# A change to a kernel

A Trainium2 kernel in raw Bass. Each change is traced through the code before it is run; then its result is given, and at the end why.

## The inputs

From the reference program:

~~~python
kernel_name = 'mk_xattn_ffn_d2_seqx_r8_2bdd24'
~~~

The reference program's inputs, by name, type and shape:

~~~text
x: float32 [4, 256, 256]
ctx_1024: float32 [4, 256, 128]
mask_BxS2_bf1: bool [4, 256]
L0_xattn_Wq: float32 [256, 2048]
L0_xattn_Wk: float32 [128, 1024]
L0_xattn_Wv: float32 [128, 1024]
L0_xattn_Wo: float32 [2048, 256]
L0_ffn_gate_w: float32 [8, 256]
L0_ffn_w_gate: float32 [8, 256, 176]
L0_ffn_w_up: float32 [8, 256, 176]
L0_ffn_w_down: float32 [8, 176, 256]
L0_ffn_shgate_w: float32 [256]
L0_ffn_shw_gate: float32 [256, 352]
L0_ffn_shw_up: float32 [256, 352]
L0_ffn_shw_down: float32 [352, 256]
L1_xattn_in_proj_w: float32 [256, 128]
L1_xattn_conv_w: float32 [256, 1, 4]
L1_xattn_conv_b: float32 [256]
L1_xattn_x_proj_w: float32 [40, 256]
L1_xattn_dt_proj_w: float32 [256, 8]
L1_xattn_dt_proj_b: float32 [256]
L1_xattn_A_log: float32 [256, 16]
L1_xattn_D: float32 [256]
L1_ffn_gate_w: float32 [256, 768]
L1_ffn_up_w: float32 [256, 768]
L1_ffn_down_w: float32 [768, 256]
L1_ffn_gate_scale: float32 [768]
L1_ffn_up_scale: float32 [768]
L1_ffn_down_scale: float32 [256]
~~~

## The kernel

This version passes the check below. Parts that the changes do not touch are left out, as marked.

~~~python
from contextlib import ExitStack
import concourse.bass as bass
from concourse import mybir
F32 = mybir.dt.float32
F32R = mybir.dt.float32r
U8 = mybir.dt.uint8
I32 = mybir.dt.int32
ALU = mybir.AluOpType
ACT = mybir.ActivationFunctionType
AX = mybir.AxisListType
P = 128
B, T, D = 4, 256, 256
C = 128
H, G = 16, 8
TT = T // P
DB = D // P
E, HE, HS = 8, 176, 352
J0 = -(-(E * HE + HS) // P)
HID1 = 768
J1 = HID1 // P
NS, RANK, TAPS = 16, 8, 4
ET = 2
PAIR = 2 * T
UNITS = B * G
# ... lines 25 to 31 stand in the diff
LOG1P = [0.9999999705406568, -0.49999501516786626, 0.3331927134249427, -0.2484436989243044, 0.19111431080478863,
         -0.13674769705383674, 0.07836166801762622, -0.02958850739253811, 0.005253457797007794]
SMALL = [
    ("ident", P), ("in_w", ET * P), ("xp_w", ET * P), ("dt_w", ET * P), ("a_log", ET * NS),
    ("conv_w", ET * TAPS), ("conv_b", ET), ("dt_b", ET), ("d_skip", ET), ("g_scale", J1),
    ("u_scale", J1), ("route_w", DB * 10), ("lower", E * E), ("sel", NS),
]
SMALL_AT = {}
SMALL_COLS = 0
for _name, _n in SMALL:
    SMALL_AT[_name] = (SMALL_COLS, SMALL_COLS + _n)
# ... lines 43 to 66 stand in the diff
            steps.append(("T", i - 1))
        if 2 <= i <= UNITS + 1:
            steps.append(("V", i - 2))
        if i < UNITS:
            steps.append(("N", i))
        if i >= 3:
            steps.append(("O", i - 3))
            if (i - 3) % G == G - 1:
                steps.append(("res", (i - 3) // G))
# ... lines 76 to 117 stand in the diff
    with stack:
        def sb(name, shape, dt=F32):
            return stack.enter_context(nc.sbuf_tensor(name, shape, dt))
        def sem(name):
            return stack.enter_context(nc.semaphore(name))
        xs = sb("xs", [P, B * TT, D])
        cn = [sb(f"cn_{s}", [P, B * TT, C], F32R) for s in ("hi", "lo")]
        ct = [sb(f"ct_{s}", [P, B * T], F32R) for s in ("hi", "lo")]
# ... lines 126 to 129 left out
        nw = [sb(f"nw_{s}", [P, G * 512], F32R) for s in ("hi", "lo")]
        xnt = [sb(f"xnt_{s}", [P, DB, B * T], F32R) for s in ("hi", "lo")]
        qt = [sb(f"qt_{s}", [P, 2, 512], F32R) for s in ("hi", "lo")]
        prob = sb("prob", [P, 4, 512])
        pt = [sb(f"pt_{s}", [P, TT, 2, T], F32R) for s in ("hi", "lo")]
        ot = [sb(f"ot_{s}", [P, 2, 512], F32R) for s in ("hi", "lo")]
# ... lines 136 to 151 left out
        xc = front[:, 0:2, :]
        bb = front[:, 0:2, :]
        uu = front[:, 2:4, :]
        da = front[:, 2:4, :]
        dtt = sb("dtt", [P, ET, 512])
        dtu = sb("dtu", [P, ET, 512])
# ... lines 158 to 163 left out
        lg = sb("lg", [P, 4, 10])
# ... lines 165 to 174 left out
        in_split = [sb(f"in_split_{s}", [P, ET * P], F32R)[:, :] for s in ("hi", "lo")]
        q1c = cmp_[:, :]
        bank = [stack.enter_context(nc.psum_tensor(f"bank{i}", [P, 512], F32)) for i in range(8)]
        misc = bank[7]
        def small_(name):
            a, b = SMALL_AT[name]
            return sm[:, a:b]
        ident = small_("ident")
        in_w, xp_w = small_("in_w"), small_("xp_w")
# ... lines 184 to 194 stand in the diff
        out_done = sem("out_done")
        a_chain, v_chain, g_const, q1_added = sem("a_chain"), sem("v_chain"), sem("g_const"), sem("q1_added")
        misc_filled, misc_done = sem("misc_filled"), sem("misc_done")
# ... lines 198 to 200 left out
        mv_ready, rstd_ready = sem("mv_ready"), sem("rstd_ready")
        xn_ready, xt_hi = sem("xn_ready"), sem("xt_hi")
        q_filled, q_hi, q_lo = sem("q_filled"), sem("q_hi"), sem("q_lo")
# ... lines 204 to 206 left out
        v_filled, o_hi, o_lo, o_summed = (sem(n) for n in ("v_filled", "o_hi", "o_lo", "o_summed"))
        res_done = sem("res_done")
        mbias_ready = sem("mbias_ready")
        pre_tanh, pre_u, pre_bc_hi, pre_dtl, pre_na, pre_e, dt_ready, dtu_ready = (
            sem(n) for n in ("pre_tanh", "pre_u", "pre_bc_hi", "pre_dtl", "pre_na", "pre_e", "dt_ready", "dtu_ready"))
        a_exp, sel_ready = sem("a_exp"), sem("sel_ready")
        b_ready, da_ready, dbu_ready, scanned, hc_ready, y_added = (
            sem(n) for n in ("b_ready", "da_ready", "dbu_ready", "scanned", "hc_ready", "y_added"))
        yg_norm, yg_tanh, yg_ready = sem("yg_norm"), sem("yg_tanh"), sem("yg_ready")
        lg_ready, lg_exp, cm_ready, ct_hi = (sem(n) for n in ("lg_ready", "lg_exp", "cm_ready", "ct_hi"))
        w_hi, w_lo = sem("w_hi"), sem("w_lo")
        q1_scale, q1_round, w1_ready = sem("q1_scale"), sem("q1_round"), sem("w1_ready")
        g_filled, u_filled, c_filled = sem("g_filled"), sem("u_filled"), sem("c_filled")
        h_tanh, h_g, h_u, h_c, h_hi, h_lo = (sem(n) for n in ("h_tanh", "h_g", "h_u", "h_c", "h_hi", "h_lo"))
# ... lines 221 to 236 stand in the diff
        def _(sp):
            sp.dma_start(xs[:, 0:TT, :], x.rearrange("(n p) d -> p n d", p=P)[:, 0:TT, :]).then_inc(x_in, 16)
            sp.dma_start(sm[:, :], small).then_inc(small_in, 16)
            sp.dma_start(prob[:, 0:2, :].rearrange("p a n -> p (a n)"), ctx_t).then_inc(ctx_in, 16)
            sp.dma_start(prob[:, 2:4, :].rearrange("p a n -> p (a n)").rearrange("p (n c) -> p n c", c=C),
# ... lines 242 to 244 left out
            sp.dma_start(xs[:, TT:, :], x.rearrange("(n p) d -> p n d", p=P)[:, TT:, :]).then_inc(x_in, 16)
            sp.dma_start(mask_sb[:, :], mask.unsqueeze(0).to_broadcast([P, B * T])).then_inc(mask_in, 16)
            sp.dma_start(dscale[:, :], down_scale.unsqueeze(0).to_broadcast([P, D])).then_inc(dsc_in, 16)
# ... lines 248 to 250 left out
            for n, (kind, a) in enumerate(ffn_loads):
                if n == 0:
                    sp.wait_ge(n_filled, G)
# ... lines 254 to 264 left out
        def _(pe):
            def three(bank_ap, a, b, start, stop, skip=False):
                terms = [(a[0], b[0])]
                if b[1] is not None:
                    terms.append((a[0], b[1]))
                if a[1] is not None:
                    terms.append((a[1], b[0]))
                for n, (l, r) in enumerate(terms):
                    last = nc.tensor.matmul(bank_ap, l, r, start=start and n == 0, stop=stop and n == len(terms) - 1,
                                            skip_group_check=skip)
                return last
            def take_misc(key):
                if use[key]:
                    pe.wait_ge(misc_done, use[key])
            def fold(g):
                pe.wait_ge(fold_in[g % 2], 16 * (g // 2 + 1))
                wq = stage_fold[:, g % 2, 0:512]
# ... lines 282 to 286 left out
                for h in range(2):
                    for d in range(DB):
                        last = nc.tensor.matmul(bank[2 + g % 2][:, (h * DB + d) * P:(h * DB + d + 1) * P],
                                                wq[:, h * D + d * P:h * D + (d + 1) * P], wk, start=True, stop=True)
                last.then_inc(m_filled, 1)
                if g >= 2:
                    pe.wait_ge(n_lo, g - 1)
# ... lines 294 to 299 stand in the diff
                    for t in range(TT):
# ... lines 301 to 319 stand in the diff
                for e in range(ET):
                    last = nc.tensor.matmul(misc[:, :], xp_w[:, e * P:(e + 1) * P], uu[:, e, :], start=e == 0, stop=e == ET - 1)
                last.then_inc(misc_filled, 1)
                pe.wait_ge(pre_dtl, p + 1)
                for e in range(ET):
                    take_misc(("dt", p, e))
                    nc.tensor.matmul(misc[:, :], dt_w[:, e * P:(e + 1) * P], dtl[:, :], start=True, stop=True).then_inc(misc_filled, 1)
            def scan_b(v):
                take_misc(("B", v))
                nc.tensor.matmul(misc[:, :], sel[0:64, v % NS, :], bc[0:64, :], start=True, stop=True).then_inc(misc_filled, 1)
            def scan_c(v):
                take_misc(("C", v))
                nc.tensor.matmul(misc[:, :], sel[64:128, v % NS, :], bc[64:128, :], start=True, stop=True).then_inc(misc_filled, 1)
            def q_part(u):
                b, g = divmod(u, G)
                pe.wait_ge(misc_done, use[("ln", (0, b))] + 1)
# ... lines 336 to 345 left out
            def r_part(u):
# ... lines 347 to 349 left out
            def s_part(u):
# ... lines 351 to 360 left out
            def t_part(u):
# ... lines 362 to 372 left out
            def v_part(u):
# ... lines 374 to 381 left out
            def o_part(u):
# ... lines 383 to 386 left out
                for t in range(TT):
                    for h in range(2):
                        last = three(bank[0][:, t * D:(t + 1) * D],
                                     [w[:, u % 2, h * T + t * P:h * T + (t + 1) * P] for w in ot],
# ... lines 391 to 397 stand in the diff
                    at = p * PAIR + t * P
                    for d in range(DB):
# ... lines 400 to 405 stand in the diff
                    last = nc.tensor.transpose(misc[0:64, t * P:(t + 1) * P], cm[:, t, :], ident)
                last.then_inc(misc_filled, 1)
            def g_part(m):
                k, j = ITEMS[m]
                p = k % 2
                if k < 2:
                    pe.wait_ge(w_lo, j + 1)
                    ws = [w[j % WSLOTS] for w in wslot]
                    pe.wait_ge(misc_done, use[("ln", (1, 2 * p + 1))] + 1)
                else:
                    pe.wait_ge(w1_ready, j + 1)
                    ws = [w1slot[j], None]
                    pe.wait_ge(misc_done, use[("ln", (3, 2 * p + 1))] + 1)
# ... lines 419 to 436 left out
            def d_part(m):
                k, j = ITEMS[m]
                pe.wait_ge(h_lo, m + 1)
                down = 2 * DB * P
                if k < 2:
                    ws = [w[j % WSLOTS][:, down:down + D] for w in wslot]
                else:
                    ws = [w1slot[j][:, down:down + D], None]
                if j == 0:
                    if k >= 2:
                        pe.wait_ge(acc_done, k - 1)
                    elif k == 1:
                        pe.wait_ge(o_lo, UNITS)
                    else:
                        pe.wait_ge(res_done, B)
                        pe.wait_ge(q_lo, UNITS)
                banks = acc_banks(k)
# ... lines 454 to 463 stand in the diff
                    for e in range(ET):
# ... lines 465 to 471 stand in the diff
        @block.scalar
        def _(act):
            def copy(dst, src, scale=1.0):
                return nc.scalar.activation(dst, src, ACT.Copy, scale=scale)
            def misc_ready(key):
                act.wait_ge(misc_filled, use[key] + 1)
            def ctx(_):
                act.wait_ge(ctx_in, 32)
                copy(ct[0][:, :], prob[:, 0:2, :].rearrange("p a n -> p (a n)"))
                copy(cn[0][:, :, :].rearrange("p n c -> p (n c)"),
                     prob[:, 2:4, :].rearrange("p a n -> p (a n)")).then_inc(ctx_hi, 1)
                act.wait_ge(small_in, 16)
# ... lines 484 to 486 left out
            def fold(g):
                act.wait_ge(m_filled, g + 1)
                copy(mw[0][:, g * 512:(g + 1) * 512], bank[2 + g % 2][:, :]).then_inc(m_hi, 1)
                act.wait_ge(n_filled, g + 1)
                copy(nw[0][:, g * 512:(g + 1) * 512], bank[4 + g % 2][:, :]).then_inc(n_hi, 1)
            def ln(arg):
                kind, b = arg
                if kind == 1:
                    act.wait_ge(q_filled, G * (b + 1))
                elif kind == 3:
                    act.wait_ge(u_filled, LAST[b // 2] + 1)
                misc_ready(("ln", arg))
                copy(xnt[0][:, :, b * T:(b + 1) * T], misc[:, :].rearrange("p (d t) -> p d t", d=DB)).then_inc(xt_hi, 1)
            def link(ins):
                chain[0] += 1
# ... lines 502 to 511 stand in the diff
                copy(dtl[:, :], misc[0:RANK, :], 0.5).then_inc(pre_dtl, 1)
                for e in range(ET):
                    act.wait_ge(pre_u, 2 * p + 2)
                    nc.scalar.activation(ys[:, e, p * PAIR:(p + 1) * PAIR], uu[:, e, :], ACT.Copy, scale=dhalf[:, e:e + 1])
                for e in range(ET):
                    misc_ready(("dt", p, e))
                    nc.scalar.activation(xc[:, e, :], misc[:, :], ACT.Identity, bias=dt_b[:, e:e + 1]).then_inc(misc_done, 1)
                act.wait_ge(misc_done, use[("dt", p, 1)] + 1)
                link(nc.scalar.activation(dtt[:, :, :], xc[:, :, :], ACT.Abs))
                nc.scalar.activation(dtt[:, :, :], dtt[:, :, :], ACT.Exp, scale=-1.0)
                nc.scalar.activation(xc[:, :, :], xc[:, :, :], ACT.Relu).then_inc(pre_e, 1)
            def scan_b(v):
                p, n = divmod(v, NS)
                misc_ready(("B", v))
                if n >= 2:
                    act.wait_ge(dbu_ready, 2 * (v - 1))
# ... lines 528 to 530 left out
                for e in range(ET):
                    if n:
                        act.wait_ge(scanned, 2 * v - 1 + e)
                    nc.scalar.activation(da[:, e, :].rearrange("p (b l) -> p b l", b=2)[:, :, 1:T],
                                         dtt[:, e, :].rearrange("p (b l) -> p b l", b=2)[:, :, 1:T], ACT.Exp,
                                         scale=acoef[:, e, n:n + 1]).then_inc(da_ready, 1)
            def q_part(u):
# ... lines 538 to 541 left out
            def r_part(u):
                act.wait_ge(q_left, u + 1)
                copy(qt[1][:, u % 2, :], bank[1][:, :]).then_inc(q_lo, 1)
            def s_part(u):
# ... lines 546 to 553 left out
            def t_part(u):
                for h in range(2):
# ... lines 556 to 558 left out
                    copy(pt[0][:, :, h, :], bank[4 + h][:, :].rearrange("p (s t) -> p s t", s=TT)).then_inc(t_hi, 1)
            def v_part(u):
                act.wait_ge(v_filled, u + 1)
# ... lines 562 to 579 stand in the diff
            def g_part(m):
                k, j = ITEMS[m]
                act.wait_ge(g_filled, m + 1)
                if m >= 4:
                    act.wait_ge(h_lo, m - 3)
                if k < 2:
                    nc.scalar.activation(prob[:, m % 4, :], bank[2][:, :], ACT.Tanh, scale=0.5).then_inc(h_tanh, 1)
# ... lines 587 to 604 stand in the diff
        @block.vector
        def _(dve):
            v_ = nc.vector
            chain = [0]
            def link(ins):
                chain[0] += 1
                ins.then_inc(v_chain, 1)
                dve.wait_ge(v_chain, chain[0])
            def misc_ready(key):
                dve.wait_ge(misc_filled, use[key] + 1)
            def ctx(_):
                dve.wait_ge(ctx_hi, 1)
                v_.tensor_tensor(ct[1][:, :], prob[:, 0:2, :].rearrange("p a n -> p (a n)"), ct[0][:, :].bitcast(F32), ALU.subtract)
                v_.tensor_tensor(cn[1][:, :, :].rearrange("p n c -> p (n c)"), prob[:, 2:4, :].rearrange("p a n -> p (a n)"),
                                 cn[0][:, :, :].rearrange("p n c -> p (n c)").bitcast(F32), ALU.subtract).then_inc(ctx_lo, 1)
# ... lines 620 to 628 left out
                v_.tensor_tensor(in_split[1], in_w, in_split[0].bitcast(F32), ALU.subtract)
                v_.tensor_copy(sel[:, :, :], small_("sel").unsqueeze(2).to_broadcast([P, NS, P])).then_inc(sel_ready, 1)
                dve.wait_ge(mask_in, 16)
                v_.reduce_max(mask_any[:, :], mask_sb[:, :].rearrange("p (b t) -> p b t", b=B), AX.X)
            def fold(g):
                for w, b, hi, lo in ((mw, 2, m_hi, m_lo), (nw, 4, n_hi, n_lo)):
# ... lines 635 to 641 stand in the diff
                for t in range(TT):
# ... lines 643 to 700 stand in the diff
                    s = ring[:, i % 3, :]
                    dve.wait_ge(da_ready, i + 1)
                    dve.wait_ge(dbu_ready, i + 1)
                    v_.tensor_tensor_scan(s, da[:, e, :], s, 0.0, ALU.mult, ALU.add).then_inc(scanned, 1)
                misc_ready(("C", v))
                for e in range(ET):
                    i = 2 * v + e
                    s = ring[:, i % 3, :]
                    dve.wait_ge(scanned, i + 1)
                    v_.tensor_tensor(s, s, misc[:, :], ALU.mult).then_inc(hc_ready if e == 0 else misc_done, 1)
            def q_part(u):
                b, g = divmod(u, G)
                if g == 0:
                    if u == 0:
                        dve.wait_ge(mask_in, 16)
                    v_.tensor_scalar(mask_bias[:, b % 2, :], mask_sb[:, b * T:(b + 1) * T], 1.0, MASKED,
                                     ALU.subtract, ALU.mult).then_inc(mbias_ready, 1)
            def s_part(u):
# ... lines 719 to 734 left out
            def t_part(u):
                for h in range(2):
                    dve.wait_ge(t_hi, 2 * u + h + 1)
                    v_.tensor_tensor(pt[1][:, :, h, :], bank[4 + h][:, :].rearrange("p (s t) -> p s t", s=TT),
                                     pt[0][:, :, h, :].bitcast(F32), ALU.subtract).then_inc(t_lo, 1)
            def n_part(u):
# ... lines 741 to 743 left out
                v_.tensor_scalar(s_inv[:, u % 2, :], s_inv[:, u % 2, :], mask_any[:, b:b + 1], None, ALU.mult).then_inc(p_inv, 1)
            def v_part(u):
                dve.wait_ge(o_hi, u + 1)
                v_.tensor_tensor(ot[1][:, u % 2, :], bank[6][:, :], ot[0][:, u % 2, :].bitcast(F32), ALU.subtract).then_inc(o_lo, 1)
            def res(b):
                dve.wait_ge(o_summed, G * (b + 1))
# ... lines 750 to 756 stand in the diff
                L = lg[:, :, 0:E]
                a = L.unsqueeze(2).to_broadcast([P, 4, E, E])
                c = L.unsqueeze(3).to_broadcast([P, 4, E, E])
                v_.tensor_tensor(gt[:, :, :, :], a, c, ALU.is_gt)
                link(v_.tensor_tensor(eq[:, :, :, :], a, c, ALU.is_equal))
                low = small_("lower").unsqueeze(1).to_broadcast([P, 4, E * E])
                eqf = eq[:, :, :, :].rearrange("p t e j -> p t (e j)")
                link(v_.tensor_tensor(eqf, eqf, low, ALU.mult))
                link(v_.tensor_tensor(gt[:, :, :, :], gt[:, :, :, :], eq[:, :, :, :], ALU.add))
                link(v_.reduce_sum(rk[:, :, :], gt[:, :, :, :], AX.X))
                link(v_.tensor_scalar(rk[:, :, :], rk[:, :, :], 1.5, None, ALU.is_lt))
                link(v_.reduce_max(r1[:, :, :].rearrange("p t n -> p (t n)"), L, AX.X))
                link(v_.tensor_tensor(L, L, r1[:, :, :].to_broadcast([P, 4, E]), ALU.subtract))
                v_.tensor_scalar(lg[:, :, E:E + 1], lg[:, :, E:E + 1], -1.0, None, ALU.mult).then_inc(lg_ready, 1)
                dve.wait_ge(lg_exp, p + 1)
                W = ex[:, :, 0:E]
                link(v_.tensor_tensor(W, W, rk[:, :, :], ALU.mult))
                link(v_.reduce_sum(r1[:, :, :].rearrange("p t n -> p (t n)"), W, AX.X))
                link(v_.reciprocal(r1[:, :, :], r1[:, :, :]))
                link(v_.tensor_tensor(W, W, r1[:, :, :].to_broadcast([P, 4, E]), ALU.mult))
                S = ex[:, :, E:E + 1]
                link(v_.tensor_scalar(S, S, 1.0, None, ALU.add))
# ... lines 779 to 784 stand in the diff
                k, j = ITEMS[m]
                t = prob[:, m % 4, :]
                dve.wait_ge(h_tanh, m + 1)
                v_.scalar_tensor_tensor(t, t, 1.0, bank[2][:, :], ALU.add, ALU.mult).then_inc(h_g, 1)
                dve.wait_ge(u_filled, m + 1)
                dve.wait_ge(h_g, m + 1)
                v_.tensor_tensor(t, t, bank[3][:, :], ALU.mult).then_inc(h_u, 1)
                dve.wait_ge(h_u, m + 1)
                if k < 2:
                    dve.wait_ge(c_filled, m + 1)
                    v_.tensor_tensor(t, t, bank[4][:, :], ALU.mult).then_inc(h_c, 1)
                else:
                    v_.tensor_scalar(t, t, ucoef[:, j:j + 1], None, ALU.mult).then_inc(h_c, 1)
            def w1_part(j):
# ... lines 799 to 809 left out
            def acc(k):
                p = k % 2
                dve.wait_ge(d_done, LAST[k] + 1)
                for n, bk in enumerate(acc_banks(k)):
# ... lines 814 to 817 left out
                    else:
                        if k == 2 and n == 0:
                            dve.wait_ge(dsc_in, 16)
                        for t in range(2):
                            last = v_.tensor_tensor(xn[:, t, :], sums[:, t, :], dscale[:, :], ALU.mult)
                        link(last)
                        v_.tensor_tensor(rows, rows, xn[:, :, :], ALU.add).then_inc(out_ready, 1)
                        dve.wait_ge(out_ready, 2 * p + n + 1)
# ... lines 826 to 846 stand in the diff
        @block.gpsimd
        def _(pool):
            gp = nc.gpsimd
            def n_part(u):
                s = prob[:, u % 2 * 2:u % 2 * 2 + 2, :].rearrange("p h (t s) -> p (h t) s", t=TT)
                pool.wait_ge(p_inv, u + 1)
                gp.tensor_tensor(s, s, s_inv[:, u % 2, :].unsqueeze(2).to_broadcast([P, 4, T]), ALU.mult).then_inc(p_norm, 1)
            def scan_b(v):
                pool.wait_ge(misc_done, use[("B", v)] + 1)
                if v % NS == 0:
                    pool.wait_ge(dtu_ready, v // NS + 1)
                for e in range(ET):
# ... lines 859 to 861 left out
                    gp.tensor_tensor(ring[:, i % 3, :], dtu[:, e, :], bb[:, v % 2, :], ALU.mult).then_inc(dbu_ready, 1)
            def scan_c(v):
                p = v // NS
                for e in range(ET):
# ... lines 866 to 869 left out
                    else:
                        pool.wait_ge(misc_done, use[("C", v)] + 1)
                    if i >= 2:
# ... lines 873 to 886 stand in the diff
                pool.wait_ge(w_hi, m + 1)
                gp.tensor_tensor(wslot[1][m % WSLOTS], stage_ffn[:, slot, :], wslot[0][m % WSLOTS].bitcast(F32), ALU.subtract).then_inc(w_lo, 1)
            def w1_part(j):
                slot, _ = ffn_slot[("W1", j)]
                w = stage_ffn[:, slot, :]
                pool.wait_ge(q1_scale, j + 1)
                gp.tensor_tensor(w, w, q1c[:, :], ALU.add).then_inc(q1_added, 1)
                pool.wait_ge(q1_added, j + 1)
# ... lines 895 to 907 stand in the diff
           L0_ffn_w_up, L0_ffn_w_down, L0_ffn_shgate_w, L0_ffn_shw_gate, L0_ffn_shw_up, L0_ffn_shw_down,
           L1_xattn_in_proj_w, L1_xattn_conv_w, L1_xattn_conv_b, L1_xattn_x_proj_w, L1_xattn_dt_proj_w,
           L1_xattn_dt_proj_b, L1_xattn_A_log, L1_xattn_D, L1_ffn_gate_w, L1_ffn_up_w, L1_ffn_down_w,
# ... lines 911 to 918 left out
    ctx = np.ascontiguousarray(ctx_1024).reshape(B * T, C)
    wq = np.asarray(L0_xattn_Wq).reshape(D, G, 2, P)
# ... lines 921 to 931 left out
        cut = lambda w: w.reshape(DB, P, n, P).transpose(2, 1, 0, 3).reshape(n, P, DB * P)
# ... lines 933 to 936 left out
    xp = np.asarray(L1_xattn_x_proj_w)
# ... lines 938 to 944 left out
    route = np.zeros((D, 10), f32)
# ... lines 946 to 969 left out
    for name, a in arrays.items():
        given[f"in_{name}"] = a = np.ascontiguousarray(a)
        args.append(nc.dram_tensor(f"in_{name}", a.shape, mybir.dt.from_np(a.dtype), kind="ExternalInput").ap())
# ... lines 973 to 976 left out
~~~

## The check

Each version is built for the chip and then run in the instruction-level simulator with its race detector on. The run must end, and the outputs must be finite and agree with the reference within bounds. A version can fail by a data race, a semaphore race, a deadlock, NaN or inf, wrong values, a read of memory that it has not written, or a refusal by the build. The simulator fills memory that was never written with NaN and refuses most reads of bytes that still belong to an earlier tile.

## Change 1, to the kernel above

~~~diff
--- before.py
+++ after.py
@@ -25,7 +25,9 @@
 FOLD_COLS = 2 * 2 * D + 2 * C
 FFN_COLS = 2 * DB * P + D
 LAG = 3
+SOFT = 3
 WSLOTS = 5
+W_AT = ((0, 29), (1, 30), (2, 31), (3, 32), (4, 33))
 ATT_SCANS = 18
 EPS = 1e-5
 MASKED = 1e30
@@ -43,24 +45,39 @@
     SMALL_COLS += _n
 def ffn_items():
     items = []
-    for s in range(J0 + LAG):
-        items += [(0, s)] if s < J0 else []
+    for s in range(J0 - 1):
         items += [(1, s - LAG)] if s >= LAG else []
+        items += [(0, s)]
+    items += [(1, j) for j in range(J0 - 1 - LAG, J0 - WSLOTS + 1)] + [(0, J0 - 1)]
+    items += [(1, j) for j in range(J0 - WSLOTS + 1, J0)]
     return items + [(k, j) for k in (2, 3) for j in range(J1)]
 ITEMS = ffn_items()
+LAST = [max(m for m, (k, _) in enumerate(ITEMS) if k == phase) for phase in range(4)]
 def timeline():
-    steps = [("ctx", 0), ("ln", (0, 0)), ("conv", 0), ("fold", 0), ("fold", 1), ("dt", 0), ("fold", 2), ("fold", 3),
-             ("softplus", 0), ("fold", 4), ("fold", 5), ("fold", 6), ("fold", 7), ("ln", (0, 1)), ("scanB", 0), ("Q", 0), ("R", 0)]
-    v, scans = 0, ATT_SCANS
+    norm = lambda kind, b: [("stat", (kind, b)), ("norm", (kind, b)), ("ln", (kind, b))]
+    steps = [("ctx", 0)] + norm(0, 0) + [
+        ("conv", (0, 0)), ("conv", (0, 1)), ("fold", 0), ("fold", 1), ("dt", 0), ("fold", 2), ("fold", 3),
+        ("soft", (0, 0)), ("soft", (0, 1)), ("fold", 4), ("fold", 5), ("soft", (0, 2)), ("fold", 6), ("fold", 7)]
+    steps += norm(0, 1) + [("scanB", 0), ("Q", 0), ("R", 0)]
+    beside = {}
+    for b in (2, 3):
+        for n, step in enumerate(norm(0, b)):
+            beside.setdefault((b - 1) * G - 5 + n, []).append(step)
+    for b in (0, 1, 2):
+        for n, step in enumerate(norm(1, b)):
+            beside.setdefault((b + 1) * G + 4 + n, []).append(step)
+    beside.setdefault(24, []).append(("gate", 0))
+    for j, i in W_AT:
+        beside.setdefault(i, []).append(("W", j))
+    v, scans, prep = 0, ATT_SCANS, []
     for i in range(UNITS + 3):
-        b, g = divmod(i, G)
         if i + 1 < UNITS:
             steps.append(("Q", i + 1))
         if i < UNITS:
             steps.append(("S", i))
         if i + 1 < UNITS:
             steps.append(("R", i + 1))
-        now = v < scans and i * scans >= v * UNITS
+        now = v < scans and i * scans >= v * UNITS and not prep
         if now:
             steps.append(("scanC", v))
         if 1 <= i <= UNITS:
@@ -76,42 +93,47 @@
         if now:
             v += 1
             if v == NS:
-                steps += [("conv", 1), ("dt", 1), ("softplus", 1)]
-            steps.append(("scanB", v))
-        if g == 4 and b in (0, 1):
-            steps.append(("ln", (0, b + 2)))
-        if g == 5 and b in (1, 2, 3):
-            steps.append(("ln", (1, b - 1)))
-        if i >= UNITS:
-            steps.append(("W", i - UNITS))
-    steps += [("route", 0), ("ln", (1, 3))]
+                prep = [("conv", (1, 0)), ("conv", (1, 1)), ("dt", 1)] + [("soft", (1, n)) for n in range(SOFT)] + [("scanB", v)]
+            else:
+                steps.append(("scanB", v))
+        elif prep:
+            steps.append(prep.pop(0))
+        steps += beside.pop(i, [])
+        if i == UNITS - 1:
+            steps.append(("comb", 0))
+        if i > UNITS:
+            steps.append(("G", i - UNITS - 1))
+    assert not beside and not prep, (beside, prep)
+    steps += norm(1, 3) + [("gate", 1), ("comb", 1)]
     wq = 0
+    tail = []
     for m, (k, j) in enumerate(ITEMS):
-        steps.append(("G", m))
-        if m >= 1:
-            steps.append(("D", m - 1))
-            if m == LAST[0] + 1:
-                steps.append(("acc", 0))
-            elif ITEMS[m - 1][0] != k and k >= 2:
-                steps.append(("acc", k - 1))
-        if k == 0 and 3 <= j + 1 < J0:
-            steps.append(("W", j + 1))
-        if m == 1:
-            steps.append(("route", 1))
-        elif m > 1 and v < 2 * NS:
+        now = m > 2 and v < 2 * NS and m % 1 == 0
+        if now:
             steps.append(("scanC", v))
             v += 1
-            if v < 2 * NS:
-                steps.append(("scanB", v))
-        if m >= J0 and m % 2 == 0 and wq < J1:
+        if m >= 2:
+            steps.append(("G", m))
+            steps.append(("D", m - 2))
+            if ITEMS[m - 2][0] == 1 and ITEMS[m - 2][1] + WSLOTS < J0:
+                steps.append(("W", ITEMS[m - 2][1] + WSLOTS))
+        for q in range(3):
+            if m == LAST[q] + 2:
+                steps.append(("acc", q))
+        if now and v < 2 * NS:
+            steps.append(("scanB", v))
+        if m >= 6 and m % 3 == 0 and wq < J1:
             steps.append(("W1", wq))
             wq += 1
         for p in range(2):
             if m == LAST[p] + 2:
-                steps += [("gatey", 2 * p), ("gatey", 2 * p + 1), ("ln", (3, 2 * p)), ("ln", (3, 2 * p + 1))]
-    steps += [("D", len(ITEMS) - 1), ("acc", 3)]
+                a, b = 2 * p, 2 * p + 1
+                tail = [[("stat", (2, a)), ("ynorm", a), ("stat", (2, b)), ("ymul", a), ("ynorm", b)],
+                        [("yt", a), ("ymul", b), ("stat", (3, a)), ("norm", (3, a)), ("yt", b)], [("stat", (3, b)), ("ln", (3, a)), ("norm", (3, b)), ("ln", (3, b))]]
+        if tail:
+            steps += tail.pop(0)
+    steps += [("D", len(ITEMS) - 2), ("D", len(ITEMS) - 1), ("acc", 3)]
     return steps
-LAST = [max(m for m, (k, _) in enumerate(ITEMS) if k == phase) for phase in range(4)]
 STEPS = timeline()
 def build_program(nc, x, ctx_n, ctx_t, fold_w, ffn_w, small, expert_sel, mask, down_scale, out):
     stack = ExitStack()
@@ -184,11 +206,15 @@
         dt_w = small_("dt_w")[0:RANK, :]
         conv_w, conv_b, dt_b, d_skip = (small_(n) for n in ("conv_w", "conv_b", "dt_b", "d_skip"))
         wslot = [[w[:, s * FFN_COLS:(s + 1) * FFN_COLS] for s in range(WSLOTS)] for w in mw]
-        w1slot = [nw[1][:, 1024 + n * FFN_COLS:1024 + (n + 1) * FFN_COLS] for n in range(4)]
+        w1slot = [nw[1][:, 512 + n * FFN_COLS:512 + (n + 1) * FFN_COLS] for n in range(2)]
         w1slot += [t[:, :, :, :].rearrange("p s h t -> p (s h t)")[:, 0:FFN_COLS] for t in pt]
-        hid = [[w[:, s * 512:(s + 1) * 512] for s in range(2)] for w in nw]
-        esel = nw[0][0:64, 1024:1024 + J0 * P]
-        combt = [nw[0][0:64, 2816:2816 + 512], nw[0][0:64, 3328:3328 + 512]]
+        w1slot += [t[:, :, :].rearrange("p h t -> p (h t)")[:, 0:FFN_COLS] for t in ot]
+        esel = nw[0][0:64, 0:J0 * P]
+        combt = [nw[0][0:64, J0 * P:J0 * P + 512], nw[1][0:64, 0:512]]
+        HID_AT = J0 * P + 512
+        hid = [[w[:, HID_AT + s * 512:HID_AT + (s + 1) * 512] for s in range(3)] for w in nw]
+        def nw_free(cols):
+            return UNITS - G + -(-cols // 512)
         x_in, small_in, ctx_in, mask_in, esel_in, dsc_in = (sem(n) for n in ("x_in", "small_in", "ctx_in", "mask_in", "esel_in", "dsc_in"))
         fold_in = [sem(f"fold_in{i}") for i in range(2)]
         ffn_in = [sem(f"ffn_in{i}") for i in range(3)]
@@ -221,16 +247,15 @@
         d_done, acc_done, out_ready = sem("d_done"), sem("acc_done"), sem("out_ready")
         use = {}
         for kind, arg in STEPS:
-            mine = {"ln": [("ln", arg)], "conv": [("in", arg, 0), ("in", arg, 1)], "dt": [("xp", arg), ("dt", arg, 0), ("dt", arg, 1)],
-                    "scanB": [("B", arg)], "scanC": [("C", arg)], "gatey": [("yt", arg)],
-                    "route": [("lg", arg), ("cT", arg)]}.get(kind, [])
+            mine = {"ln": [("ln", arg)], "conv": [("in",) + arg] if kind == "conv" else [], "dt": [("xp", arg), ("dt", arg, 0), ("dt", arg, 1)],
+                    "scanB": [("B", arg)], "scanC": [("C", arg)], "yt": [("yt", arg)], "gate": [("lg", arg)], "comb": [("cT", arg)]}.get(kind, [])
             for key in mine:
                 use[key] = len(use)
         ln_no = {arg: n for n, arg in enumerate(a for k, a in STEPS if k == "ln")}
+        stat_no = {arg: n for n, arg in enumerate(a for k, a in STEPS if k == "stat")}
         def acc_banks(k):
             return (bank[0], bank[1]) if k % 2 == 0 else (bank[5], bank[6])
-        loads = [(k, a) for k, a in STEPS if k in ("fold", "W", "W1")]
-        ffn_loads = [x for x in loads if x[0] != "fold"]
+        ffn_loads = [x for x in STEPS if x[0] in ("W", "W1")]
         ffn_slot = {key: (n % 3, n // 3 + 1) for n, key in enumerate(ffn_loads)}
         block = stack.enter_context(nc.Block())
         @block.sync
@@ -294,6 +319,8 @@
                 nc.tensor.matmul(bank[4 + g % 2][:, :], wv, wo, start=True, stop=True).then_inc(n_filled, 1)
             def ln(arg):
                 kind, b = arg
+                if ln_no[arg] == 0:
+                    pe.wait_ge(small_in, 16)
                 pe.wait_ge(xn_ready, ln_no[arg] + 1)
                 take_misc(("ln", arg))
                 for d in range(DB):
@@ -301,19 +328,16 @@
                         last = nc.tensor.transpose(misc[:, d * T + t * P:d * T + (t + 1) * P],
                                                    xn[:, t, d * P:(d + 1) * P], ident)
                 last.then_inc(misc_filled, 1)
-            def conv(p):
+            def conv(arg):
+                p, e = arg
                 pair = slice(p * PAIR, (p + 1) * PAIR)
-                if p == 0:
-                    pe.wait_ge(small_in, 16)
+                if p == 0 and e == 0:
                     pe.wait_ge(ctx_lo, 1)
                     pe.wait_ge(ctx_in, 32)
-                cth, ctl = ct[0][:, pair], ct[1][:, pair]
-                for e in range(ET):
-                    take_misc(("in", p, e))
-                    if p == 0 and e == 0:
-                        pe.wait_ge(sel_ready, 1)
-                    w = [t[:, e * P:(e + 1) * P] for t in in_split]
-                    three(misc[:, :], w, (cth, ctl), True, True).then_inc(misc_filled, 1)
+                    pe.wait_ge(sel_ready, 1)
+                take_misc(("in", p, e))
+                w = [t[:, e * P:(e + 1) * P] for t in in_split]
+                three(misc[:, :], w, (ct[0][:, pair], ct[1][:, pair]), True, True).then_inc(misc_filled, 1)
             def dt_part(p):
                 take_misc(("xp", p))
                 pe.wait_ge(pre_u, 2 * p + 2)
@@ -391,7 +415,7 @@
                                      [w[:, g * 512 + h * D:g * 512 + (h + 1) * D] for w in nw],
                                      g == 0 and t == 0 and h == 0, g == G - 1 and h == 1, skip=True)
                 last.then_inc(o_summed, 1)
-            def route(p):
+            def gate(p):
                 take_misc(("lg", p))
                 pe.wait_ge(misc_done, use[("ln", (1, 2 * p + 1))] + 1)
                 for t in range(4):
@@ -400,6 +424,7 @@
                         last = three(misc[:, t * 10:(t + 1) * 10], [w[:, d, at:at + P] for w in xnt],
                                      [w[:, d * 10:(d + 1) * 10] for w in rw], d == 0, d == DB - 1)
                 last.then_inc(misc_filled, 1)
+            def comb(p):
                 take_misc(("cT", p))
                 pe.wait_ge(cm_ready, p + 1)
                 for t in range(4):
@@ -454,10 +479,10 @@
                 n_items = J0 if k < 2 else J1
                 for t in range(4):
                     last = three(banks[t // 2][:, t % 2 * D:(t % 2 + 1) * D],
-                                 [w[m % 2][:, t * P:(t + 1) * P] for w in hid], ws,
+                                 [w[m % 3][:, t * P:(t + 1) * P] for w in hid], ws,
                                  j == 0 and t % 2 == 0, j == n_items - 1, skip=True)
                 last.then_inc(d_done, 1)
-            def gatey(b):
+            def yt(b):
                 take_misc(("yt", b))
                 pe.wait_ge(yg_ready, b + 1)
                 for t in range(TT):
@@ -465,7 +490,7 @@
                         last = nc.tensor.transpose(misc[:, t * D + e * P:t * D + (e + 1) * P], ysb[:, e, t * P:(t + 1) * P], ident)
                 last.then_inc(misc_filled, 1)
             do = {"fold": fold, "ln": ln, "conv": conv, "dt": dt_part, "scanB": scan_b, "scanC": scan_c, "Q": q_part, "S": s_part,
-                  "R": r_part, "T": t_part, "V": v_part, "O": o_part, "route": route, "G": g_part, "D": d_part, "gatey": gatey}
+                  "R": r_part, "T": t_part, "V": v_part, "O": o_part, "gate": gate, "comb": comb, "G": g_part, "D": d_part, "yt": yt}
             for kind, a in STEPS:
                 if kind in do:
                     do[kind](a)
@@ -502,10 +527,10 @@
                 ins.then_inc(a_chain, 1)
                 act.wait_ge(a_chain, chain[0])
             chain = [0]
-            def conv(p):
-                for e in range(ET):
-                    act.wait_ge(misc_done, use[("in", p, e)] + 1)
-                    nc.scalar.activation(dtu[:, e, :], xc[:, e, :], ACT.Tanh, scale=0.5).then_inc(pre_tanh, 1)
+            def conv(arg):
+                p, e = arg
+                act.wait_ge(misc_done, use[("in", p, e)] + 1)
+                nc.scalar.activation(dtu[:, e, :], xc[:, e, :], ACT.Tanh, scale=0.5).then_inc(pre_tanh, 1)
             def dt_part(p):
                 misc_ready(("xp", p))
                 copy(bc[:, :], misc[:, :], 0.5).then_inc(pre_bc_hi, 1)
@@ -562,18 +587,19 @@
                 if u >= 2:
                     act.wait_ge(o_summed, u - 1)
                 copy(ot[0][:, u % 2, :], bank[6][:, :]).then_inc(o_hi, 1)
-            def route(p):
+            def gate(p):
                 act.wait_ge(lg_ready, p + 1)
                 nc.scalar.activation(ex[:, :, 0:9], lg[:, :, 0:9], ACT.Exp).then_inc(lg_exp, 1)
+            def comb(p):
                 misc_ready(("cT", p))
                 if p == 0:
-                    act.wait_ge(o_summed, UNITS)
+                    act.wait_ge(o_summed, nw_free(J0 * P + 512))
                 copy(combt[p], misc[0:64, :]).then_inc(ct_hi, 1)
             def w_part(m):
                 slot, times = ffn_slot[("W", m)]
                 act.wait_ge(ffn_in[slot], 16 * times)
-                if m == 0:
-                    act.wait_ge(q_filled, UNITS)
+                if m < WSLOTS:
+                    act.wait_ge(q_filled, UNITS - G + -(-(m + 1) * FFN_COLS // 512))
                 if m >= WSLOTS:
                     act.wait_ge(d_done, ITEMS.index((1, m - WSLOTS)) + 1)
                 copy(wslot[0][m % WSLOTS], stage_ffn[:, slot, :]).then_inc(w_hi, 1)
@@ -587,18 +613,18 @@
                 else:
                     nc.scalar.activation(prob[:, m % 4, :], bank[2][:, :], ACT.Tanh, scale=gcoef[:, j:j + 1]).then_inc(h_tanh, 1)
                 act.wait_ge(h_c, m + 1)
-                if m >= 2:
-                    act.wait_ge(d_done, m - 1)
+                if m >= 3:
+                    act.wait_ge(d_done, m - 2)
                 else:
-                    act.wait_ge(o_summed, UNITS)
-                copy(hid[0][m % 2], prob[:, m % 4, :]).then_inc(h_hi, 1)
-            def gatey(b):
+                    act.wait_ge(o_summed, nw_free(HID_AT + 512 * (m + 1)))
+                copy(hid[0][m % 3], prob[:, m % 4, :]).then_inc(h_hi, 1)
+            def ynorm(b):
                 act.wait_ge(yg_norm, b + 1)
                 if b:
                     act.wait_ge(misc_filled, use[("yt", b - 1)] + 1)
                 nc.scalar.activation(ysb[:, :, :], xn[:, :, :], ACT.Tanh, scale=0.5).then_inc(yg_tanh, 1)
             do = {"ctx": ctx, "fold": fold, "ln": ln, "conv": conv, "dt": dt_part, "scanB": scan_b, "Q": q_part, "R": r_part, "S": s_part, "T": t_part,
-                  "V": v_part, "route": route, "W": w_part, "G": g_part, "gatey": gatey}
+                  "V": v_part, "gate": gate, "comb": comb, "W": w_part, "G": g_part, "ynorm": ynorm}
             for kind, a in STEPS:
                 if kind in do:
                     do[kind](a)
@@ -635,7 +661,10 @@
                     at = slice(g * 512, (g + 1) * 512)
                     dve.wait_ge(hi, g + 1)
                     v_.tensor_tensor(w[1][:, at], bank[b + g % 2][:, :], w[0][:, at].bitcast(F32), ALU.subtract).then_inc(lo, 1)
-            def normalise(b, readers):
+            def stat(arg):
+                kind, b = arg
+                if kind == 0:
+                    dve.wait_ge(x_in, 16 if b == 0 else 32)
                 for t in range(TT):
                     last = v_.bn_stats(bn[:, t, :], xs[:, b * TT + t, :])
                 link(last)
@@ -643,58 +672,60 @@
                     last = v_.bn_aggr(mv[:, t, :], bn[:, t, :])
                 link(last)
                 v_.tensor_scalar(rstd[:, :].unsqueeze(2), mv[:, :, 1:2], EPS, None, ALU.add).then_inc(mv_ready, 1)
-                normed[0] += 1
-                dve.wait_ge(rstd_ready, normed[0])
-                if readers:
-                    dve.wait_ge(misc_filled, readers)
+            def normalise(arg):
+                kind, b = arg
+                dve.wait_ge(rstd_ready, stat_no[arg] + 1)
+                if xn_use[0]:
+                    dve.wait_ge(misc_filled, xn_use[0])
                 for t in range(TT):
                     last = v_.tensor_scalar(xn[:, t, :], xs[:, b * TT + t, :], mv[:, t, 0:1], rstd[:, t:t + 1],
                                             ALU.subtract, ALU.mult)
                 return last
-            last_xn_use = [0]
-            normed = [0]
+            xn_use = [0]
+            def norm(arg):
+                normalise(arg).then_inc(xn_ready, 1)
+                xn_use[0] = use[("ln", arg)] + 1
             def ln(arg):
                 kind, b = arg
-                if kind == 0:
-                    dve.wait_ge(x_in, 16 if b == 0 else 32)
-                normalise(b, last_xn_use[0]).then_inc(xn_ready, 1)
-                last_xn_use[0] = use[("ln", arg)] + 1
                 dve.wait_ge(xt_hi, ln_no[arg] + 1)
                 at = slice(b * T, (b + 1) * T)
                 v_.tensor_tensor(xnt[1][:, :, at], misc[:, :].rearrange("p (d t) -> p d t", d=DB),
                                  xnt[0][:, :, at].bitcast(F32), ALU.subtract).then_inc(misc_done, 1)
-            def conv(p):
-                for e in range(ET):
-                    misc_ready(("in", p, e))
-                    if p and e == 0:
-                        dve.wait_ge(scanned, 2 * NS)
-                        dve.wait_ge(dbu_ready, 2 * NS)
-                    w = conv_w[:, e * TAPS:(e + 1) * TAPS]
-                    link(v_.tensor_scalar(xc[:, e, :], misc[:, :], w[:, TAPS - 1:TAPS], conv_b[:, e:e + 1], ALU.mult, ALU.add))
-                    for back in range(1, TAPS):
-                        o = xc[:, e, :].rearrange("p (b l) -> p b l", b=2)[:, :, back:T]
-                        i = misc[:, :].rearrange("p (b l) -> p b l", b=2)[:, :, 0:T - back]
-                        last = v_.scalar_tensor_tensor(o, i, w[:, TAPS - 1 - back:TAPS - back], o, ALU.mult, ALU.add)
-                        if back < TAPS - 1:
-                            link(last)
-                    last.then_inc(misc_done, 1)
-                for e in range(ET):
-                    dve.wait_ge(pre_tanh, 2 * p + e + 1)
-                    v_.scalar_tensor_tensor(uu[:, e, :], dtu[:, e, :], 1.0, xc[:, e, :], ALU.add, ALU.mult).then_inc(pre_u, 1)
+            def conv(arg):
+                p, e = arg
+                misc_ready(("in", p, e))
+                if p and e == 0:
+                    dve.wait_ge(scanned, 2 * NS)
+                    dve.wait_ge(dbu_ready, 2 * NS)
+                w = conv_w[:, e * TAPS:(e + 1) * TAPS]
+                link(v_.tensor_scalar(xc[:, e, :], misc[:, :], w[:, TAPS - 1:TAPS], conv_b[:, e:e + 1], ALU.mult, ALU.add))
+                for back in range(1, TAPS):
+                    o = xc[:, e, :].rearrange("p (b l) -> p b l", b=2)[:, :, back:T]
+                    i = misc[:, :].rearrange("p (b l) -> p b l", b=2)[:, :, 0:T - back]
+                    last = v_.scalar_tensor_tensor(o, i, w[:, TAPS - 1 - back:TAPS - back], o, ALU.mult, ALU.add)
+                    if back < TAPS - 1:
+                        link(last)
+                last.then_inc(misc_done, 1)
+                dve.wait_ge(pre_tanh, 2 * p + e + 1)
+                v_.scalar_tensor_tensor(uu[:, e, :], dtu[:, e, :], 1.0, xc[:, e, :], ALU.add, ALU.mult).then_inc(pre_u, 1)
             def dt_part(p):
                 dve.wait_ge(pre_dtl, p + 1)
                 for a in (32, 96):
                     last = v_.scalar_tensor_tensor(bc[a:a + 32, :], misc[a:a + 32, :], 0.5, bc[a:a + 32, :].bitcast(F32),
                                                    ALU.mult, ALU.subtract)
                 last.then_inc(misc_done, 1)
-            def softplus(p):
-                dve.wait_ge(pre_e, p + 1)
-                link(v_.tensor_scalar(dtu[:, :, :], dtt[:, :, :], LOG1P[-1], None, ALU.mult))
-                for c in LOG1P[-2::-1]:
+            def softplus(arg):
+                p, n = arg
+                if n == 0:
+                    dve.wait_ge(pre_e, p + 1)
+                    link(v_.tensor_scalar(dtu[:, :, :], dtt[:, :, :], LOG1P[-1], None, ALU.mult))
+                each = -(-len(LOG1P[:-1]) // SOFT)
+                for c in LOG1P[-2::-1][n * each:(n + 1) * each]:
                     link(v_.scalar_tensor_tensor(dtu[:, :, :], dtu[:, :, :], c, dtt[:, :, :], ALU.add, ALU.mult))
-                link(v_.tensor_tensor(dtt[:, :, :], dtu[:, :, :], xc[:, :, :], ALU.add))
-                link(v_.scalar_tensor_tensor(dtu[:, :, :], dtt[:, :, :], 0.5, uu[:, :, :], ALU.mult, ALU.mult))
-                v_.memset(da.rearrange("p e (b l) -> p (e b) l", b=2)[:, :, 0:1], 0.0).then_inc(dtu_ready, 1)
+                if n == SOFT - 1:
+                    link(v_.tensor_tensor(dtt[:, :, :], dtu[:, :, :], xc[:, :, :], ALU.add))
+                    link(v_.scalar_tensor_tensor(dtu[:, :, :], dtt[:, :, :], 0.5, uu[:, :, :], ALU.mult, ALU.mult))
+                    v_.memset(da.rearrange("p e (b l) -> p (e b) l", b=2)[:, :, 0:1], 0.0).then_inc(dtu_ready, 1)
             def scan_c(v):
                 for e in range(ET):
                     i = 2 * v + e
@@ -750,7 +781,7 @@
                 rows = xs[:, b * TT:(b + 1) * TT, :]
                 v_.tensor_tensor(rows, rows, bank[0][:, :].rearrange("p (t d) -> p t d", t=TT), ALU.add).then_inc(res_done, 1)
                 dve.wait_ge(res_done, b + 1)
-            def route(p):
+            def gate(p):
                 misc_ready(("lg", p))
                 v_.tensor_copy(lg[:, :, :], misc[:, 0:40].rearrange("p (t n) -> p t n", t=4)).then_inc(misc_done, 1)
                 dve.wait_ge(misc_done, use[("lg", p)] + 1)
@@ -779,6 +810,7 @@
                 link(v_.reciprocal(S, S))
                 v_.tensor_scalar(cm[:, :, 0:E + 1], ex[:, :, 0:E + 1], 0.5, None, ALU.mult)
                 v_.tensor_scalar(cm[:, :, 32:32 + E + 1], ex[:, :, 0:E + 1], 0.5, None, ALU.mult).then_inc(cm_ready, 1)
+            def comb(p):
                 dve.wait_ge(ct_hi, p + 1)
                 v_.tensor_tensor(combt[p][32:64, :], misc[32:64, :], combt[p][32:64, :].bitcast(F32), ALU.subtract).then_inc(misc_done, 1)
             def g_part(m):
@@ -826,21 +858,23 @@
                 if k < 2:
                     last.then_inc(acc_done, 1)
                     dve.wait_ge(acc_done, k + 1)
-            def gatey(b):
-                normalise(b, last_xn_use[0]).then_inc(yg_norm, 1)
-                dve.wait_ge(yg_norm, b + 1)
+            def ynorm(b):
+                normalise((2, b)).then_inc(yg_norm, 1)
+            def ymul(b):
                 dve.wait_ge(yg_tanh, b + 1)
                 link(v_.scalar_tensor_tensor(ysb[:, :, :], ysb[:, :, :], 1.0, xn[:, :, :], ALU.add, ALU.mult))
                 dve.wait_ge(y_added, 2 * NS * (b // 2 + 1))
                 for e in range(ET):
                     last = v_.tensor_tensor(ysb[:, e, :], ysb[:, e, :], ys[:, e, b * T:(b + 1) * T], ALU.mult)
                 last.then_inc(yg_ready, 1)
+            def yt(b):
                 misc_ready(("yt", b))
                 rows = xs[:, b * TT:(b + 1) * TT, :]
                 v_.scalar_tensor_tensor(rows, misc[:, :].rearrange("p (t d) -> p t d", t=TT), 0.5, rows, ALU.mult, ALU.add).then_inc(misc_done, 1)
                 dve.wait_ge(misc_done, use[("yt", b)] + 1)
-            do = {"ctx": ctx, "fold": fold, "ln": ln, "conv": conv, "dt": dt_part, "softplus": softplus, "scanC": scan_c, "Q": q_part, "S": s_part, "T": t_part,
-                  "N": n_part, "V": v_part, "res": res, "route": route, "G": g_part, "W1": w1_part, "acc": acc, "gatey": gatey}
+            do = {"ctx": ctx, "fold": fold, "stat": stat, "norm": norm, "ln": ln, "conv": conv, "dt": dt_part, "soft": softplus, "scanC": scan_c, "Q": q_part, "S": s_part, "T": t_part,
+                  "N": n_part, "V": v_part, "res": res, "gate": gate, "comb": comb, "G": g_part, "W1": w1_part, "acc": acc,
+                  "ynorm": ynorm, "ymul": ymul, "yt": yt}
             for kind, a in STEPS:
                 if kind in do:
                     do[kind](a)
@@ -873,14 +907,12 @@
                         pool.wait_ge(y_added, i - 1)
                     gp.tensor_tensor(y, y, ring[:, i % 3, :], ALU.add).then_inc(y_added, 1)
             def esel_load():
-                pool.wait_ge(o_summed, UNITS)
+                pool.wait_ge(o_summed, nw_free(J0 * P))
                 gp.dma_start(esel, expert_sel).then_inc(esel_in, 16)
-            normed = [0]
             gp.memset(neg_half[:, :], -0.5).then_inc(g_const, 1)
             pool.wait_ge(g_const, 1)
-            def rstd_part(_):
-                normed[0] += 1
-                pool.wait_ge(mv_ready, normed[0])
+            def rstd_part(arg):
+                pool.wait_ge(mv_ready, stat_no[arg] + 1)
                 gp.tensor_tensor(rstd[:, :], rstd[:, :], neg_half[:, :], ALU.pow).then_inc(rstd_ready, 1)
             def w_part(m):
                 slot, times = ffn_slot[("W", m)]
@@ -895,13 +927,11 @@
                 gp.tensor_tensor(w, w, q1c[:, :], ALU.subtract).then_inc(q1_round, 1)
             def g_part(m):
                 pool.wait_ge(h_hi, m + 1)
-                gp.tensor_tensor(hid[1][m % 2], prob[:, m % 4, :], hid[0][m % 2].bitcast(F32), ALU.subtract).then_inc(h_lo, 1)
-            do = {"ln": rstd_part, "gatey": rstd_part, "N": n_part, "scanB": scan_b, "scanC": scan_c, "W": w_part, "W1": w1_part, "G": g_part}
-            loaded = False
+                gp.tensor_tensor(hid[1][m % 3], prob[:, m % 4, :], hid[0][m % 3].bitcast(F32), ALU.subtract).then_inc(h_lo, 1)
+            do = {"stat": rstd_part, "N": n_part, "scanB": scan_b, "scanC": scan_c, "W": w_part, "W1": w1_part, "G": g_part}
             for kind, a in STEPS:
-                if kind == "route" and not loaded:
+                if (kind, a) == ("comb", 0):
                     esel_load()
-                    loaded = True
                 if kind in do:
                     do[kind](a)
 def kernel(x, ctx_1024, mask_BxS2_bf1, L0_xattn_Wq, L0_xattn_Wk, L0_xattn_Wv, L0_xattn_Wo, L0_ffn_gate_w, L0_ffn_w_gate,
~~~

### Trace

1. Hunks in order.
 - Constants: `SOFT`, `W_AT`.
 - `ffn_items`/`timeline`: item order reworked, `LAST` moved, `ln` split into stat/norm/ln, `conv` split per e, softplus in three parts, route split into gate/comb, gatey split into ynorm/ymul/yt. D lags G by two items; W1 comes at m=6, 9, 12, ...
 - Layout: `w1slot`, `esel`, `combt`, `hid` move inside `nw`; two w1 slots move to `ot`; `nw_free` is new.
 - `use`/`stat_no`/loads tables.
 - PE: small_in wait moved to the first ln, conv per e, gate/comb, `hid[m % 3]`, yt.
 - ACT: conv, gate/comb, W waits on `q_filled`, hid waits, ynorm.
 - DVE: stat/normalise/norm, conv, softplus, comb, ynorm/ymul/yt.
 - Pool: esel wait, rstd index, `hid[m % 3]`, dispatch.

2. Item order. E*HE+HS = 1056, so J0 = 9 and J1 = 6. `range(8)` gives (0,0),(0,1),(0,2),(1,0),(0,3),(1,1),(0,4),(1,2),(0,5),(1,3),(0,6),(1,4),(0,7). `range(5, 5)` is empty, then (0,8) follows, then (1,5) to (1,8). That is 18 items, then 12 more. LAST = [13, 17, 23, 29]. Each pair is present once.

3. Can W loads deadlock? W(5) is emitted at m=5 after D(3), item (1,0), and ACT waits `d_done` 4. PE reaches D(3) after G(5), and ACT emits G(5) before W(5). W(8) follows D(9), item (1,3), at m=11, ahead of item 13, (0,8). The five initial W steps sit at i=29..33. For W(4), the wait is 24+ceil(3840/512) = 32 units, and Q(31) is emitted at i=30. No cycle appears there.

4. Do D steps meet acc in order? acc(0) is emitted at m=15, after D(13). D(18), with k=2 and j=0, waits `acc_done` 1 and is emitted at m=20. acc(1) at m=19 follows D(17). These counts agree.

5. The tail. At m=15: stat(2,0), ynorm 0, stat(2,1), ymul 0, ynorm 1. ACT's ynorm(1) waits for PE's yt(0), which PE reaches at m=16 after G(16) and D(14). D(14) needs h_lo 15, already reachable; yt(0) needs `yg_ready` 1, given by ymul(0), earlier on DVE. DVE's G(16) depends on ACT after that. The printed waits form no cycle. ln(3,1) is emitted at m=17, before G(18). Scans: v=16 starts at m=3 and v=31 is at m=18, before ymul of pair 1 at m=19 or later.

6. The new nw layout, added in columns. FFN_COLS = 2*2*128+256 = 768. nw has 8*512 = 4096 columns.
 - `esel`: nw[0] 0:1152. `combt[0]`: nw[0] 1152:1664. `combt[1]`: nw[1] 0:512.
 - HID_AT = 1664. `hid[h][s]`: nw[h] 1664:2176, 2176:2688, 2688:3200.
 - `w1slot[0]`: nw[1] 512:1280. `w1slot[1]`: nw[1] 1280:2048.
 Slots 2..5 lie in pt (1024 columns each) and ot (1024 each), and 768 fits. Bounds hold everywhere.

7. Do `w1slot[1]` and `hid[1][0]` share bytes? Yes: nw[1] columns 1664:2048, 384 fp32 columns. Before the change hid was at 0:1024 and w1slot at 1024:4096, disjoint. Both are live in the same phase now, so lifetimes decide.

8. Lifetimes. `if m >= 6 and m % 3 == 0` emits W1(0) at m=6 and W1(1) at m=9. hid slot 0 serves m=0, 3, 6, 9, 12, ..., 27. At m=9 the order is G(9), D(7), W1(1); D(9), which reads `hid[1][0]`, comes in iteration m=11. W1 appears in the dispatch of DVE and Pool only. Pool's printed half works on `stage_ffn` in place and raises `q1_round`; the rest of DVE's `w1_part` is left out, but `w1slot[j]` is what PE reads after `w1_ready`, so DVE must fill it (ACT has no W1 entry).

9. Does anything order DVE's fill of `w1slot[1]` against PE's D(9)? PE's D(9) waits `h_lo` 10, raised by Pool's g_part(9), issued before Pool's W1(1). That orders the Pool write before D(9), not D(9) before the fill. A wait by DVE for D(9) would be needed. D(9) sits on PE behind G(10) and G(11), whose banks are freed by DVE's G(10), issued after W1(1); such a wait at that point would tend toward a cycle, and nothing printed hints at one. The engines run in parallel and, as the Trainium skill's overview states, synchronise only through semaphores. The fill and the read of columns 1664:2048 are therefore unordered.

10. Could the values survive if the fill happened late? No. Pool's g_part(12), `gp.tensor_tensor(hid[1][m % 3], ...)`, later writes nw[1] 1664:2176, again at 15 and 18. G(19), item (2,1), reads `w1slot[1]`, whose columns 384:768 (the later half of its second 256-column block and all of the down block) would then hold hidden residuals. So wrong weights follow on any schedule.

11. Remaining places. `nw_free`: hid m=0 waits 29, m=1 waits 30, m=2 waits 31 on `o_summed`; unit 24+g reads columns g*512, so 2176 needs g=0..4, which is 29. That closes. comb(0) at i=31 needs 28, and O(28) is emitted just before it. esel needs 27. `hid[0][m % 3]` reuse waits `d_done` m-2, which covers D(m-3). prob slot 0 for G(0) at i=33 follows unit 30's T at i=31. Softplus: 8 coefficients in chunks of 3, 3, 2 cover all.

12. Weighing. The overlap of `hid[1][0]` with `w1slot[1]` is certain by arithmetic. The race detector meets it first, around W1(1) against D(9). The wrong values at G(19) come later. A race report is the forecast; wrong values would be second.

Verdict before the run: it fails with a data race (chance of passing: 4 in 100).

### Result

The version passed the check.

## Why change 1 passed

A near version deadlocked:

~~~text
DeadlockException: Deadlock detected!
simulate(): machine quiescent with 18 timeline(s) still parked — deadlock:
  core 0 I-112: parked on SemWait { wait: SyncWait { sync_type: semaphore, id: 187, ant_name: Some("out_ready"), wait_mode: sem_ge_imm, wait_value: Some(1), wait_reg: None }, receive_overhead_ns: 0 }
  core 0 I-3362: parked on SemWait { wait: SyncWait { sync_type: semaphore, id: 117, ant_name: Some("misc_done"), wait_mode: sem_ge_imm, wait_value: Some(90), wait_reg: None }, receive_overhead_ns: 12 }
[cut]
~~~

From that version to this one:

~~~diff
--- before.py
+++ after.py
@@ -46,7 +46,9 @@
 def ffn_items():
     items = []
-    for s in range(J0 + LAG):
+    for s in range(J0 - 1):
         items += [(1, s - LAG)] if s >= LAG else []
-        items += [(0, s)] if s < J0 else []
+        items += [(0, s)]
+    items += [(1, j) for j in range(J0 - 1 - LAG, J0 - WSLOTS + 1)] + [(0, J0 - 1)]
+    items += [(1, j) for j in range(J0 - WSLOTS + 1, J0)]
     return items + [(k, j) for k in (2, 3) for j in range(J1)]
 ITEMS = ffn_items()
@@ -114,4 +116,6 @@
             steps.append(("G", m))
             steps.append(("D", m - 2))
+            if ITEMS[m - 2][0] == 1 and ITEMS[m - 2][1] + WSLOTS < J0:
+                steps.append(("W", ITEMS[m - 2][1] + WSLOTS))
         for q in range(3):
             if m == LAST[q] + 2:
@@ -119,6 +123,4 @@
         if now and v < 2 * NS:
             steps.append(("scanB", v))
-        if k == 1 and 5 <= j + LAG + 1 < J0 or k == 0 and j < LAG and 5 <= j + 1:
-            steps.append(("W", j + LAG + 1))
         if m >= 6 and m % 3 == 0 and wq < J1:
             steps.append(("W1", wq))
~~~

`E, HE, HS = 8, 176, 352` gives 1408 + 352 = 1760, so J0 is 14. The code's layout rule is `HID_AT = J0 * P + 512` = 2304. `hid[1][0]` therefore starts beyond `w1slot[1]`, which ends at 2048.

The tight place is the tail. PE runs `STEPS` in order, and the first k=2 item, G(28), waits `use[("ln", (3, 2 * p + 1))] + 1` with p = 0. So `ln (3, 1)` must be emitted before G(28).

In the near version (0,13) follows (1,10), which makes LAST[0] 24. The tail for p = 0 then runs at m = 26, 27 and 28, and `ln (3, 1)` is appended after `("G", m)` at m = 28. PE waits at G(28) for a step further down its own queue.

The message fits. There are 94 `use` entries, and the last four are yt 2, yt 3, ln (3,2) and ln (3,3). So `ln (3, 1)` has number 89 and its wait value is 90: `misc_done` at 90. I-3362 is likely that wait, and `out_ready` starves behind it.

Here `[(0, J0 - 1)]` precedes (1,10), LAST[0] is 23, and the tail ends at m = 27. The replaced `W` rule emits the same loads in the same iterations.

On a chip. No chip run of this version is shown, and a pass in the simulator leaves that open.

The trace in hindsight. Step 2 went wrong: "E*HE+HS = 1056, so J0 = 9". That product takes E as 4; the printed `E, HE, HS = 8, 176, 352` gives 1760 and J0 = 14. There are 28 items before k=2, and LAST is [23, 27, 33, 39].

Step 6's HID_AT of 1664 should be 2304, with `hid` at 2304:2816, 2816:3328 and 3328:3840. The overlap in steps 7 to 10 does not exist, so neither the race nor the wrong values it predicted are in this version.

Step 5 closed the tail with m = 15 to 17. The true span is 25 to 27, directly before G(28); its check that `ln (3, 1)` is emitted before the first k=2 item used wrong numbers (m=17 and G(18)) but holds with the true ones. Step 4 has the same error: acc(0) is at m = 25 and acc(1) at m = 29. Step 3 has it too: (0,8) is item 14, not 13, and the loads run on to W(13), emitted at m = 21, ahead of item 23, (0,13).

In step 11 the waits are 28 for esel, 29 for comb(0), and 30, 31 and 32 for hid. `O` at i - 3 still supplies 29 just before comb(0) at i = 31.

To carry over. When a layout and a step list are both derived from one constant, recompute that constant from its printed line before claiming an overlap. In a reordered static schedule, check that no semaphore wait depends, directly or through other engines, on a step further down its own in-order queue.
